# A change to a kernel

A Trainium2 kernel in raw Bass. Each change is traced through the code before it is run; then its result is given, and at the end why.

## The inputs

From the reference program:

~~~python
kernel_name = 'mk_gnn_preln_d4_gnn_r32_31c411'
~~~

The reference program's inputs, by name, type and shape:

~~~text
x: float32 [256, 512]
src: int32 [8192]
dst: int32 [8192]
edge_attr_20: float32 [8192, 20]
edge_attr_3: float32 [8192, 3]
edge_attr_64: float32 [8192, 64]
edge_type_8: int32 [8192]
edge_weight: float32 [8192]
L0_gnn_W: float32 [512, 512]
L0_gnn_b: float32 [512]
L1_gnn_W: float32 [512, 512]
L1_gnn_a_src: float32 [8, 64]
L1_gnn_a_dst: float32 [8, 64]
L1_gnn_et_emb: float32 [8, 8]
L1_gnn_ln_gamma: float32 [512]
L1_gnn_ln_beta: float32 [512]
L2_gnn_W_in2f_s: float32 [128, 128]
L2_gnn_W_in2f_v: float32 [128, 128]
L2_gnn_Wf1: float32 [20, 128]
L2_gnn_bf1: float32 [128]
L2_gnn_Wf2: float32 [128, 768]
L2_gnn_bf2: float32 [768]
L2_gnn_W1_s: float32 [256, 128]
L2_gnn_W1_v: float32 [256, 128]
L2_gnn_W2_s: float32 [128, 128]
L2_gnn_W2_v: float32 [128, 128]
L3_gnn_W1: float32 [1088, 512]
L3_gnn_b1: float32 [512]
L3_gnn_W2: float32 [512, 512]
L3_gnn_b2: float32 [512]
L3_gnn_W3: float32 [1024, 512]
L3_gnn_b3: float32 [512]
L3_gnn_W4: float32 [512, 512]
L3_gnn_b4: float32 [512]
L3_gnn_gamma: float32 [512]
L3_gnn_beta: float32 [512]
~~~

## The kernel

This version passes the check below. Parts that the changes do not touch are left out, as marked.

~~~python
from contextlib import ExitStack
import numpy as np
import concourse.bass as bass
from concourse import mybir
F32 = mybir.dt.float32
F32R = mybir.dt.float32r
BF16 = mybir.dt.bfloat16
I32 = mybir.dt.int32
U8 = mybir.dt.uint8
ALU = mybir.AluOpType
ACT = mybir.ActivationFunctionType
AX = mybir.AxisListType.X
P = 128
# ... lines 14 to 16 left out
C = 512
KC = C // P
T = E // P
G = 4
GE = G * P
NG = T // G
HD = 8
F = 128
RBF = 20
LN_EPS = 1e-5
LOG2 = float(np.log(2.0))
# ... lines 28 to 34 stand in the diff
NDIG = 32 // DIGIT
NQ = 16
# ... lines 37 to 39 left out
def gnn_stack(nc, d, out, layers=4):
    with ExitStack() as ctx:
        sems = {}
        def sem(name):
            if name not in sems:
                sems[name] = ctx.enter_context(nc.semaphore(name))
            return sems[name]
        def sb(name, shape, dt=F32):
            return ctx.enter_context(nc.sbuf_tensor(name, shape, dt))
# ... lines 49 to 52 left out
        def bank(k, n=1):
            return PS[:, k * BANK:(k + n) * BANK]
        node_row = sb("node_row", [P, N])
        node_col = sb("node_col", [P, NH])
# ... lines 57 to 67 left out
        V = sb("V", [P, 4, C])
# ... lines 69 to 83 left out
        MSG = sb("MSG", [P, 2, 2, 1024], F32R)
        HT_16 = under("HT_16", 4 * KC * GE)
# ... lines 86 to 100 stand in the diff
        part = sb("part", [P, 2 * NH * HD])
# ... lines 102 to 108 stand in the diff
        upper16 = sb("upper16", [P, NQ, HD], BF16)
        Yv = sb("Yv", [P, T, 3])
# ... lines 111 to 128 left out
            names = "abcd"[:len(t.shape) - 1]
            return t[:].rearrange(f"p {' '.join(names)} -> p ({' '.join(names)})")
# ... lines 131 to 137 stand in the diff
        adjT = u(512, NH, N)
        dis = u(1024, NH)
# ... lines 140 to 142 left out
        typ = u(0, 2, CE)[0:HD].bitcast(I32)
# ... lines 144 to 160 left out
        UA = [u(0, 2, C), u(1024, 2, C)]
# ... lines 162 to 172 left out
        LAG = 5
# ... lines 174 to 178 left out
        def l3_units(g, steps, a):
            for m in range(steps):
                if a:
                    yield "a", g * G + m, m
                if l3_tile(g, m) is not None:
                    yield ("b",) + l3_tile(g, m)
        def l3_bank(kind, n, j):
            if kind == "a":
                return bank(j)
            return bank(j) if isinstance(n, int) and n >= T - G else bank(4 + j % 2)
        def l3_scratch(kind, n, j):
            if kind == "a" or isinstance(n, int) and n >= T - G:
                return l3_buf["a"][j]
            return l3_buf["b"][j % 2]
# ... lines 193 to 204 left out
        def _(sp):
# ... lines 206 to 234 left out
            if layers > 1:
                load(sp, WN[:], d["L1_WT"], "L1_W")
            if layers > 1:
                sp.wait_ge(sem("x_done"), 1)
                def types(i, b, wait):
                    c = i * 2 + b
                    if wait:
                        sp.wait_ge(sem("l1a_onehots"), c - 1)
                    sp.dma_start(typ[:, b], d["type_rows"][:, bass.ds(c * CE, CE)]).then_inc(sem(f"in_type{b}"), 16)
                types(0, 0, False)
                types(0, 1, False)
                with sp.Fori(1, NCH // 2) as i:
                    types(i, 0, True)
                    types(i, 1, True)
                sp.wait_ge(sem("l1_esd"), 1)
                load(sp, V[:, 1], row(d["L1_gamma"]), "l1_affine")
                load(sp, V[:, 2], row(d["L1_beta"]), "l1_affine")
            if layers > 2:
# ... lines 253 to 257 left out
                def rbf(i, b, wait):
                    g = i * 2 + b
                    if wait:
                        sp.wait_ge(sem("l2_h_ps"), g - 1)
                    sp.dma_start(fT[:, b], d["ea20T"][:, bass.ds(g * GE, GE)]).then_inc(sem(f"in_rbf{b}"), 16)
                rbf(0, 0, False)
                rbf(0, 1, False)
                with sp.Fori(1, NG // 2) as i:
                    rbf(i, 0, True)
                    rbf(i, 1, True)
            if layers > 3:
                sp.wait_ge(sem("l2_wsplit"), 1)
                sp.wait_ge(sem("l2_h_ps"), NG)
                load(sp, LW[:], d["L3_W1ab"], "L3_W1ab")
                sp.wait_ge(sem("l1_out"), 1)
                load(sp, V[:, 0], row(d["L3_b3"]), "l3_vectors")
                load(sp, V[:, 1], row(d["L3_b4"]), "l3_vectors")
                load(sp, V[:, 2], row(d["L3_gamma"]), "l3_vectors")
                load(sp, V[:, 3], row(d["L3_beta"]), "l3_vectors")
# ... lines 277 to 284 left out
                def feats(g, wait):
                    if wait:
                        sp.wait_ge(sem("l3_ea"), g)
                    for r in range(2):
                        sp.dma_start(ea_raw[64 * r:64 * r + 64, :],
                                     d["ea64T"][:, bass.ds(g * GE, GE)]).then_inc(sem("in_ea"), 16)
                feats(0, False)
                with sp.Fori(1, NG) as g:
                    feats(g, True)
                sp.wait_ge(sem("l3_w2split"), 1)
                load(sp, WN[:], d["L3_W4"], "L3_W4")
                sp.wait_ge(sem("l3_tab_ps"), 2)
                load(sp, LW[:], d["L3_W3"], "L3_W3")
            sp.wait_ge(sem("x_done"), layers)
# ... lines 299 to 301 left out
        def _(pool):
# ... lines 303 to 322 left out
            if layers > 2:
                def both_ends(g, b, wait):
# ... lines 325 to 331 left out
                    for j in range(G):
                        t = g * G + j
                        last = pool.tensor_scalar(EN[:, b, j], node_row[:], src_col[:, t:t + 1], None, ALU.is_equal)
                    last.then_inc(sem("l2_en"), 1)
                for g in range(NG):
                    both_ends(g, g % 2, g >= 2)
        @block.scalar
        def _(act):
            chain = Chain(act, "act_chain")
            act.preload_act_table_set("natural_log_exp_and_others")
            def rsqrt_guess(tag, v, y):
                act.wait_ge(sem("rsqrt_v"), RSQRT.index(tag) + 1)
                chain(act.activation(y, v, ACT.Ln))
                act.activation(y, y, ACT.Exp, scale=-0.5).then_inc(sem("rsqrt_y"), 1)
# ... lines 346 to 362 left out
            def filt_abs(g):
# ... lines 364 to 366 left out
                act.activation(l2_s[0], bank(7), ACT.Abs, bias=bf1[:, 0:1]).then_inc(sem("l2_abs"), 1)
                act.activation(l2_s[1], bank(7), ACT.Relu, bias=bf1[:, 0:1])
            def filt_ln(g):
                act.wait_ge(sem("l2_abs"), g + 1)
                act.activation(l2_s[0], l2_s[0], ACT.Exp, scale=-1.0).then_inc(sem("l2_exp"), 1)
                act.wait_ge(sem("l2_exp"), g + 1)
                act.activation(l2_s[0], l2_s[0], ACT.Ln, bias=1.0).then_inc(sem("l2_ln"), 1)
            if layers > 1:
# ... lines 375 to 380 left out
                act.activation(L[:], L[:], ACT.Exp).then_inc(sem("l1_p"), 1)
# ... lines 382 to 387 left out
                def tile(t, q, free):
# ... lines 389 to 391 left out
                    act.activation(MSG[:, q, 0, 0:C], l1_m[:, q], ACT.Copy).then_inc(sem("l1_hi"), 1)
# ... lines 393 to 397 left out
                            onehots_E(g + 1, 1 - b, not (first and b == 0))
                act.wait_ge(sem("l1_mg_ps"), 1)
                onehots_E(0, 0, False)
                group(0, 0, True, False)
                group(0, 1, False, False)
                with act.Fori(1, NG // 2 - 1) as i:
                    group(i, 0, False, False)
                    group(i, 1, False, False)
                group(NG // 2 - 1, 0, False, False)
                group(NG // 2 - 1, 1, False, True)
                if layers > 2:
# ... lines 409 to 412 left out
            if layers > 2:
# ... lines 414 to 418 left out
                for k in range(NH):
                    act.wait_ge(sem("l2_tab_ps"), k + 1)
                    act.activation(TAB[:, 0, 0, k], bank(5 + k), ACT.Copy,
                                   scale=float(1.0 / np.sqrt(F))).then_inc(sem("l2_tab"), 1)
                def weights(t, q, free):
# ... lines 424 to 426 left out
                    act.activation(l2_w[:, q].rearrange("p a b -> p (a b)"), bank(6), ACT.Copy,
                                   scale=ew[:, bass.ds(t, 1)]).then_inc(sem("l2_w"), 1)
# ... lines 429 to 435 left out
                def outer(t, q, free):
# ... lines 437 to 439 left out
                    for k in range(3):
                        last = act.activation(l2_m[:, q, 2 + k], l2_m[:, q, 8], ACT.Copy,
                                              scale=Yv[:, bass.ds(t, 1), k])
# ... lines 443 to 456 left out
                            filt_ln(g + 1)
                act.wait_ge(sem("in_l2_weights"), 80)
                weights(0, 0, False)
                group(0, 0, True, False)
                group(0, 1, False, False)
                with act.Fori(1, NG // 2 - 1) as i:
                    group(i, 0, False, False)
                    group(i, 1, False, False)
                group(NG // 2 - 1, 0, False, False)
                group(NG // 2 - 1, 1, False, True)
                act.wait_ge(sem("l2_aggT_ps"), 1)
# ... lines 468 to 472 left out
                act.activation(s2[:, 1], bank(4)[:, 0:N], ACT.Relu)
                chain(act.activation(s2[:, 0], s2[:, 0], ACT.Exp, scale=-1.0))
# ... lines 475 to 530 stand in the diff
            def transpose_nodes(tag, src, k0):
                pe.wait_ge(sem("h_ready"), NORMS.index(tag) + 1)
# ... lines 533 to 574 left out
            if layers > 1:
# ... lines 576 to 583 left out
                fl = lambda a: a.rearrange("p a b -> p (a b)")
                for c in range(NCH):
                    pe.wait_ge(sem("l1a_onehots"), c + 1)
# ... lines 587 to 595 left out
                    m.then_inc(sem("l1a_ps"), 1)
                def sums(k):
                    for q in range(NB):
                        pe.wait_ge(sem("l1b_digits"), k * NB + q + 1)
                        for j in range(QT):
                            t = q * QT + j
                            for h in range(NH):
                                m = pe.matmul(bank(h)[:, 0:NQ * HD], EN16[:, t, h * P:(h + 1) * P],
                                              fl(digits[q][:, j]), start=t == 0, stop=t == T - 1)
                        m.then_inc(sem("l1b_sum"), 1)
                def to_edges(out, table):
                    for t in range(T):
                        for h in range(NH):
                            m = pe.matmul(out(t), DT16[h][:, t * P:(t + 1) * P], table[:, h], start=h == 0, stop=h == 1)
                    return m
                with pe.Fori(0, NDIG - 1) as k:
                    sums(k)
                    pe.wait_ge(sem("l1b_dig"), k + 1)
                    to_edges(lambda t: bank(2)[:, t * HD:(t + 1) * HD], dig16).then_inc(sem("l1b_match"), 1)
                sums(NDIG - 1)
                pe.wait_ge(sem("l1_mx"), 1)
# ... lines 617 to 641 left out
                def group(i, b, first, last):
                    g = i * 2 + b
                    for j in range(G):
# ... lines 645 to 648 left out
                        elif not (last and b == 1):
                            pe.wait_ge(sem("l1_st"), g + 2)
                            gather(t + 1, 1 - b, 0, True)
                        if not (begin and j == 0):
                            scatter(t - 1, g if j else g - 1, b if j else 1 - b, (j - 1) % G, begin and j == 1, False)
                group(0, 0, True, False)
                group(0, 1, False, False)
                with pe.Fori(1, NG // 2 - 1) as i:
                    group(i, 0, False, False)
                    group(i, 1, False, False)
                group(NG // 2 - 1, 0, False, False)
                group(NG // 2 - 1, 1, False, True)
                if layers > 2:
                    pe.wait_ge(sem("in_l2_weights"), 80)
                    hidden(0, 0, False)
                scatter(T - 1, NG - 1, 1, G - 1, False, True)
            if layers > 2:
# ... lines 666 to 685 left out
                def weights(t, b, j, free):
# ... lines 687 to 692 left out
                    pe.matmul(bank(6), ones[:], BF2[:], start=False, stop=True).then_inc(sem("l2_w_ps"), 1)
# ... lines 694 to 723 left out
                pe.wait_ge(sem("l2_hid"), 1)
                weights(0, 0, 0, False)
                gather(0, 0, 0, False)
                group(0, 0, True, False)
                group(0, 1, False, False)
                with pe.Fori(1, NG // 2 - 1) as i:
                    group(i, 0, False, False)
                    group(i, 1, False, False)
                group(NG // 2 - 1, 0, False, False)
                group(NG // 2 - 1, 1, False, True)
                scatter(T - 1, NG - 1, 1, G - 1, False, True)
# ... lines 735 to 759 left out
            if layers > 3:
# ... lines 761 to 765 left out
                def edge_in(g, b, m):
# ... lines 767 to 778 left out
                    pe.matmul(bank(m), WEA[:, 1, s], EB[:, b], start=False, stop=True).then_inc(sem("l3a_ps"), 1)
                def edge_hid(n, b, j):
# ... lines 781 to 791 left out
                    pe.matmul(o, ones[:], B2S[:], start=False, stop=True).then_inc(sem("l3b_ps"), 1)
                def scatter(n, b, j):
# ... lines 794 to 799 left out
                    m.then_inc(sem("l3_scat"), 1)
                def body(g, b, steps=G, a=True):
                    for m in range(steps):
                        if m == LAG:
                            pe.wait_ge(sem("in_L3_W3"), 16)
                            pe.wait_ge(sem("l3b_y"), T - G)
                            for h in range(NH):
                                for k in range(KC):
                                    pe.matmul(bank(4 + h), h3T[:, k, h * P:(h + 1) * P], LW[:, k, :],
                                              start=k == 0, stop=False)
                        if a:
                            edge_in(g, b, m)
                        tile = l3_tile(g, m)
                        if tile is not None:
                            edge_hid(tile[0], b if m < LAG - G else 1 - b, tile[1])
                        tile = l3_tile(g, m - 2)
                        if tile is not None:
                            if tile[1] == 0:
                                pe.wait_ge(sem("l3_en"), g)
                            scatter(tile[0], b if m - 2 < LAG - G else 1 - b, tile[1])
                pe.wait_ge(sem("l3_ready"), 1)
                body(0, 0)
                body(1, 1)
                with pe.Fori(1, NG // 2) as i:
                    body(i * 2, 0)
                    body(i * 2 + 1, 1)
                body(NG, 0, steps=LAG + 2, a=False)
                def transpose_any(tag, src, k0):
# ... lines 828 to 842 left out
                for h in range(NH):
                    pe.wait_ge(sem("l3_u"), h + 1)
# ... lines 845 to 853 left out
        def _(dve):
            chain = Chain(dve, "dve_chain")
            tt, ts, stt, cp = dve.tensor_tensor, dve.tensor_scalar, dve.scalar_tensor_tensor, dve.tensor_copy
# ... lines 857 to 864 left out
            def moments(tag, src, counted=False):
# ... lines 866 to 872 left out
                ts(rs[:, 0], mv[:, :, 1], LN_EPS, None, ALU.add).then_inc(sem("rsqrt_v"), 1)
                dve.wait_ge(sem("rsqrt_y"), RSQRT.index(tag) + 1)
                newton(rs[:, 1], rs[:, 0], rs[:, 2])
            def relu_norm(tag):
# ... lines 877 to 880 left out
                ts(Hn[:], Hn[:], 0.0, None, ALU.max).then_inc(sem("h_ready"), 1)
# ... lines 882 to 909 left out
            if layers > 2:
                dve.wait_ge(sem("in_ea3"), 16)
                chain(tt(r_sq, Yv[:], Yv[:], ALU.mult))
                dve.tensor_reduce(r_v, r_sq, AX, ALU.add).then_inc(sem("rsqrt_v"), 1)
            def onehots0(i, k):
                for j in range(2 * G):
                    t = i * 2 * G + j
                    tile = bass.ds(t + k * (T // 2), 1)
                    ts(EN16[:, tile].rearrange("p a b -> p (a b)"), node_row16[:], dst_col[:, tile], None, ALU.is_equal)
                    last = ts(SN16[k][:, bass.ds(t, 1)].rearrange("p a b -> p (a b)"), node_row16[:], src_col[:, tile],
                              None, ALU.is_equal)
                last.then_inc(sem("l0_onehots"), 1)
# ... lines 922 to 928 stand in the diff
            for h in range(NH):
                last = tt(hW[:, h], bank(5 + h), V[:, 0], ALU.add)
            chain(last)
            if layers > 2:
                dve.wait_ge(sem("rsqrt_y"), RSQRT.index("r2") + 1)
                newton(r_y, r_v, r_sq.rearrange("p a b -> p (a b)")[:, 0:T])
                chain(ts(r_y, r_y, Y1, None, ALU.mult))
                chain(tt(Yv[:], Yv[:], r_y.unsqueeze(2).to_broadcast([P, T, 3]), ALU.mult))
# ... lines 937 to 944 left out
            cp(rs[:, 0], bank(2)[:, 0:NH]).then_inc(sem("rsqrt_v"), 1)
# ... lines 946 to 955 left out
            ts(rs[:, 3], rs[:, 0], 0.0, None, ALU.mult).then_inc(sem("x_done"), 1)
            dve.wait_ge(sem("x_done"), 1)
            def filt(g, b):
                dve.wait_ge(sem("l2_ln"), g + 1)
                stt(l2_s[2], l2_s[1], -LOG2, l2_s[0], ALU.add, ALU.add).then_inc(sem("l2_ssp"), 1)
                dve.wait_ge(sem("l2_ssp"), g + 1)
                cp(HT[:, b, 0, 0], l2_s[2]).then_inc(sem("l2_hid_hi"), 1)
                dve.wait_ge(sem("l2_hid_hi"), g + 1)
                tt(HT[:, b, 1, 0], l2_s[2], f(HT[:, b, 0, 0]), ALU.subtract).then_inc(sem("l2_hid"), 1)
            if layers > 1:
                relu_norm("n1")
                dve.wait_ge(sem("rows_cast"), 4)
                for h in range(NH):
                    for c in range(E // 2048):
# ... lines 970 to 980 stand in the diff
                    for w in range(2):
                        last = tt(l1_t[:, w], bank(5 + h), V[:, 1 + w], ALU.mult)
                    chain(last)
                    chain(dve.tensor_reduce(nt[:, :, h], l1_t.rearrange("p n (a b) -> p n a b", a=HD), AX, ALU.add))
                def split3(dst, src, rest):
                    chain(cp(dst(0), src))
                    chain(tt(rest, src, dst(0), ALU.subtract))
                    chain(cp(dst(1), rest))
                    chain(tt(rest, rest, dst(1), ALU.subtract))
                    return cp(dst(2), rest)
                split3(lambda k: NT[:, :, k], nt[:].rearrange("p a b c -> p (a b) c"),
                       part[:].rearrange("p (a b) -> p a b", b=HD)).then_inc(sem("l1_esd"), 1)
                for h in range(NH):
                    last = tt(TAB[:, 0, 1, h], bank(5 + h), f(TAB[:, 0, 0, h]), ALU.subtract)
                last.then_inc(sem("l1_tab"), 1)
                def onehots1(i, b, wait):
                    c = i * 2 + b
                    if wait:
                        dve.wait_ge(sem("l1a_ps"), c - 1)
# ... lines 1000 to 1006 stand in the diff
                    onehots1(i, 0, True)
                    onehots1(i, 1, True)
                def gathered(k):
                    return bank(k, 4).rearrange("p (t w) -> p t w", t=T)[:, :, 0:3 * HD].rearrange(
                        "p t (w h) -> p t h w", w=3)
                dve.wait_ge(sem("l1a_ps"), NCH)
                dve.wait_ge(sem("in_ew"), 16)
                chain(dve.tensor_reduce(L[:], gathered(0), AX, ALU.add))
                chain(dve.tensor_reduce(l1_em, gathered(4), AX, ALU.add))
                chain(stt(L[:], L[:], 0.2, L[:], ALU.mult, ALU.max))
                chain(stt(L[:], l1_em, 1.0, L[:], ALU.add, ALU.mult))
                chain(tt(L[:], L[:], ew[:].unsqueeze(2).to_broadcast([P, T, HD]), ALU.mult))
                chain(ts(v_bits, L[:].rearrange("p a b -> p (a b)"), 0.0, None, ALU.max))
                fl = lambda a: a.rearrange("p a b -> p (a b)")
# ... lines 1021 to 1038 left out
                for k in range(NDIG):
# ... lines 1040 to 1047 left out
                    for q in range(NB):
                        tt(digits[q], masks[q], w16[:, q * QT:(q + 1) * QT].unsqueeze(2).to_broadcast(
                            [P, QT, NQ, HD]), ALU.mult).then_inc(sem("l1b_digits"), 1)
# ... lines 1051 to 1066 left out
                    if k + 1 < NDIG:
                        cp(dig16[:], dig[:, k]).then_inc(sem("l1b_dig"), 1)
# ... lines 1069 to 1071 left out
                split3(lambda k: MX[:, :, k], f(digI[:, 0]),
                       part[:, 0:NH * HD].rearrange("p (a b) -> p a b", a=NH)).then_inc(sem("l1_mx"), 1)
                dve.wait_ge(sem("l1_mg_ps"), 1)
                chain(dve.tensor_reduce(active, gathered(3), AX, ALU.add))
                tt(L[:], L[:], active, ALU.subtract).then_inc(sem("l1_shift"), 1)
                dve.wait_ge(sem("l1_p"), 1)
                split3(lambda k: P24[:, :, k], L[:], active).then_inc(sem("l1_p24"), 1)
                def message(t, b, j, wait):
# ... lines 1080 to 1084 left out
                    tt(l1_m[:, q].rearrange("p (a b) -> p a b", a=HD), bank(4 + q).rearrange("p (a b) -> p a b", a=HD),
                       p, ALU.mult).then_inc(sem("l1_msg"), 1)
                def low(t, q):
                    dve.wait_ge(sem("l1_hi"), t + 1)
                    tt(MSG[:, q, 1, 0:C], l1_m[:, q], f(MSG[:, q, 0, 0:C]), ALU.subtract).then_inc(sem("l1_lo"), 1)
                def group(i, b, first, last):
                    g = i * 2 + b
                    begin = first and b == 0
                    for j in range(G):
                        t = g * G + j
                        message(t, b, j, not (begin and j < 2))
                        if not (begin and j == 0):
                            low(t - 1, (j - 1) % 2)
                group(0, 0, True, False)
                group(0, 1, False, False)
                with dve.Fori(1, NG // 2 - 1) as i:
                    group(i, 0, False, False)
                    group(i, 1, False, False)
                group(NG // 2 - 1, 0, False, False)
                group(NG // 2 - 1, 1, False, True)
                low(T - 1, 1)
                if layers > 2:
                    dve.wait_ge(sem("in_l2_filter"), 48)
                    split(WF2[:, 0], WF2[:, 1], LW[:, 0])
                    chain(cp(BF2[0:1], LW[0:1, 1]))
                    chain(cp(BF2[32:33], LW[32:33, 1]))
                    tt(BF2[32:33], LW[32:33, 1], f(BF2[32:33]), ALU.subtract).then_inc(sem("l2_wsplit"), 1)
# ... lines 1112 to 1125 left out
                affine_norm("n1o", l1_t, V[:, 1], V[:, 2]).then_inc(sem("x_done"), 1)
                dve.wait_ge(sem("x_done"), 2)
                ts(rs[:, 3], rs[:, 0], 0.0, None, ALU.mult).then_inc(sem("l1_out"), 1)
            if layers > 2:
# ... lines 1130 to 1135 left out
                def message(t, q, wait):
# ... lines 1137 to 1142 left out
                    ts(m[:, 1], x[:, 1], y[:, 0:1], None, ALU.mult).then_inc(sem("l2_dot"), 1)
                    dve.wait_ge(sem("l2_w"), t + 1)
                    tt(m[:, 0:9:8], x[:, 0:1].to_broadcast([P, 2, F]), w[:, 0:3:2], ALU.mult).then_inc(sem("l2_sW"), 1)
                    dve.wait_ge(sem("l2_dot"), t * 3 + 1)
                    stt(m[:, 1], x[:, 2], y[:, 1:2], m[:, 1], ALU.mult, ALU.add).then_inc(sem("l2_dot"), 1)
                    tt(m[:, 5:8], x[:, 1:4], w[:, 3:4].to_broadcast([P, 3, F]), ALU.mult)
                    dve.wait_ge(sem("l2_dot"), t * 3 + 2)
                    stt(m[:, 1], x[:, 3], y[:, 2:3], m[:, 1], ALU.mult, ALU.add).then_inc(sem("l2_dot"), 1)
                    dve.wait_ge(sem("l2_dot"), t * 3 + 3)
                    tt(m[:, 1], m[:, 1], w[:, 1], ALU.mult).then_inc(sem("l2_msg"), 1)
                def low(t, q):
                    dve.wait_ge(sem("l2_hi"), t + 1)
                    tt(MSG[:, q, 1], l2_m[:, q, 0:8].rearrange("p a b -> p (a b)"), f(MSG[:, q, 0]),
                       ALU.subtract).then_inc(sem("l2_lo"), 1)
                def group(i, b, first, last):
                    g = i * 2 + b
                    begin = first and b == 0
                    for j in range(G):
                        t = g * G + j
                        message(t, j % 2, not (begin and j < 2))
                        if not (begin and j == 0):
                            low(t - 1, (j - 1) % 2)
                        if j == 2 and not (last and b == 1):
                            filt(g + 1, 1 - b)
                group(0, 0, True, False)
                group(0, 1, False, False)
                with dve.Fori(1, NG // 2 - 1) as i:
                    group(i, 0, False, False)
                    group(i, 1, False, False)
                group(NG // 2 - 1, 0, False, False)
                group(NG // 2 - 1, 1, False, True)
                low(T - 1, 1)
                dve.wait_ge(sem("l2_scat"), T)
                c = 1.0 / float(np.sqrt(2 * F))
                for h in range(NH):
                    a = bank(2 * h, 2).rearrange("p (a b) -> p a b", a=8)
                    for k0, k1, scale in ((0, 1, c * Y0), (1, 2, c / float(np.sqrt(3.0))), (2, 5, c), (5, 8, c * Y0)):
                        last = ts(l2_agg[:, h, k0:k1], a[:, k0:k1], scale, None, ALU.mult)
                    last.then_inc(sem("l2_agg"), 1)
                dve.wait_ge(sem("l2_aggT_ps"), 1)
                cp(aggT[:, 2:6].rearrange("p a b -> p (a b)"), bank(5, 2)).then_inc(sem("l2_aggT"), 1)
# ... lines 1184 to 1187 left out
                stt(SV[:, 0], s2[:, 1], -LOG2, s2[:, 0], ALU.add, ALU.add).then_inc(sem("l2_SV"), 1)
# ... lines 1189 to 1197 left out
                ts(rs[:, 3], rs[:, 0], 0.0, None, ALU.mult).then_inc(sem("l2_out"), 1)
            if layers > 3:
# ... lines 1200 to 1212 left out
                def features(g, b):
                    dve.wait_ge(sem("in_ea"), g * 32 + 32)
                    cp(EA[:, b], ea_raw).then_inc(sem("l3_ea_hi"), 1)
                    dve.wait_ge(sem("l3_ea_hi"), g + 1)
                    tt(EA[64:P, b], ea_raw[64:P], f(EA[64:P, b]), ALU.subtract)
                    cp(EB[0:64, b], ea_raw[0:64]).then_inc(sem("l3_ea"), 1)
# ... lines 1219 to 1224 left out
                    onehot_T(DT, dst_row, b, g).then_inc(sem("l3_onehots"), 1)
                def onehots_E(g, b, wait):
                    if wait:
                        dve.wait_ge(sem("l3_scat"), g * G - G)
                    onehot_E(dst_col, b, g).then_inc(sem("l3_en"), 1)
                onehots(0, 0, False)
                onehots_D(0, 0)
                for w in range(2):
                    for h in range(NH):
# ... lines 1234 to 1302 stand in the diff
                last.then_inc(sem("l3_agg"), 1)
                dve.wait_ge(sem("in_l3_vectors"), 64)
                for h in range(NH):
# ... lines 1306 to 1325 stand in the diff
                    chain(tt(UA[1][:, h], bank(2 + h), Hn[:, h], ALU.add))
                    last = dve.bn_stats(stats[:, h], UA[1][:, h])
                chain(last)
                affine_norm("n3o", UA[1], V[:, 2], V[:, 3], counted=True).then_inc(sem("x_done"), 1)
_INS = {
    "x": lambda a: a["x"].reshape(NH, P, C).transpose(1, 0, 2),
    "idx_cols": lambda a: np.stack([a["src"].reshape(T, P).T, a["dst"].reshape(T, P).T], 1),
    "idx_rows": lambda a: np.stack([a["src"], a["dst"]]),
# ... lines 1334 to 1379 left out
~~~

## The check

Each version is built for the chip and then run in the instruction-level simulator with its race detector on. The run must end, and the outputs must be finite and agree with the reference within bounds. A version can fail by a data race, a semaphore race, a deadlock, NaN or inf, wrong values, a read of memory that it has not written, or a refusal by the build. The simulator fills memory that was never written with NaN and refuses most reads of bytes that still belong to an earlier tile.

## Change 1, to the kernel above

~~~diff
--- before.py
+++ after.py
@@ -28,7 +28,6 @@
 Y0 = float(1.0 / np.sqrt(4.0 * np.pi))
 Y1 = float(np.sqrt(3.0 / (4.0 * np.pi)))
 BANK = 512
-CLAMP = 2.0 ** 30
 CE = 1024
 NCH = E // CE
 DIGIT = 8
@@ -86,15 +85,15 @@
         HT = sb("HT", [P, 2, 2, KC, GE], F32R)
         WF2_32 = under("WF2_32", 2 * C, F32)
         WF2 = sb("WF2", [P, 2, C], F32R)
-        BF2 = sb("BF2", [64, C], F32R)
+        BF2 = sb("BF2", [P, C], F32R)
         W2S_16 = under("W2S_16", 2 * KC * C)
         W2S = sb("W2S", [P, 2, KC, C], F32R)
-        B2S = sb("B2S", [64, C], F32R)
+        B2S = sb("B2S", [P, C], F32R)
         WEA = sb("WEA", [P, 2, C], F32R)
         EA = sb("EA", [P, 2, GE], F32R)
         EB_16 = under("EB_16", 2 * GE)
         EB = sb("EB", [P, 2, GE], F32R)
-        ones = sb("ones", [64, P], F32R)
+        ones = sb("ones", [P, P], F32R)
         L = sb("L", [P, T, HD])
         NT = sb("NT", [P, 2 * NH, 3, HD], BF16)
         MX = sb("MX", [P, NH, 3, HD], BF16)
@@ -102,7 +101,7 @@
         dig = sb("dig", [P, NDIG, NH, HD])
         digI = sb("digI", [P, NDIG, NH, HD], I32)
         dig16 = sb("dig16", [P, NH, HD], BF16)
-        EMB = sb("EMB", [HD, 3, HD], BF16)
+        EMB = sb("EMB", [P, 3, HD], BF16)
         emb = sb("emb", [HD, HD])
         node_row16 = sb("node_row16", [P, N], BF16)
         upper = sb("upper", [P, NQ, HD])
@@ -131,7 +130,7 @@
         EN16 = HT_16[:].rearrange("p (t n) -> p t n", t=T)
         DT16 = [MSG_16, flat(LW).bitcast(BF16)]
         ST16 = ST_16[:].rearrange("p (s h e) -> p s h e", s=2, h=NH)
-        T8 = EB_16[0:HD].rearrange("p (s e) -> p s e", s=2)
+        T8 = EB_16[:].rearrange("p (s e) -> p s e", s=2)
         SN16 = [t[:, 0:T // 2 * N].rearrange("p (t n) -> p t n", t=T // 2) for t in (TAB_16, W2S_16)]
         P24 = TAB_16[:, 4 * NH * C:4 * NH * C + 3 * T * HD].rearrange(
             "p (t w h) -> p t w h", t=T, w=3)
@@ -475,56 +474,45 @@
                 act.activation(s2[:, 0], s2[:, 0], ACT.Ln, bias=1.0).then_inc(sem("l2_S_ln"), 1)
             if layers > 3:
                 norm("n3")
+                act.preload_act_table_set("mish")
                 transposed("n3", 3, h3T)
                 for w in range(2):
                     act.wait_ge(sem("l3_tab_ps"), w + 1)
                     for h in range(NH):
                         act.activation(TAB[:, w, 0, h], bank((5, 1)[w] + h), ACT.Copy).then_inc(sem("l3_tab_hi"), 1)
-                def start(kind, n, j):
+                def activated(kind, n, j, p):
                     act.wait_ge(sem(f"l3{kind}_ps"), n + 1)
+                    early = isinstance(n, int)
+                    if kind == "a":
+                        hi, used = HT[:, p, 0, j], "l3b_ps"
+                        count = None if early and n < 2 * G else n - j - G
+                    else:
+                        hi, used = MSG[:, j // 2, 0, j % 2 * C:(j % 2 + 1) * C], "l3_scat"
+                        count = None if early and n < G else n + 1 - G
+                    if count is not None:
+                        act.wait_ge(sem(used), count)
+                    x = l3_bank(kind, n, j)
+                    act.activation(hi, x, ACT.Mish).then_inc(sem(f"l3{kind}_hi"), 1)
                     ring = G if kind == "a" else 2
-                    if kind == "b" and isinstance(n, int) and n >= T - G:
+                    if kind == "b" and early and n >= T - G:
                         act.wait_ge(sem("l3a_lo"), T)
-                    elif not (isinstance(n, int) and n < ring):
+                    elif not (early and n < ring):
                         act.wait_ge(sem(f"l3{kind}_lo"), n + 1 - ring)
-                    act.activation(l3_scratch(kind, n, j), l3_bank(kind, n, j), ACT.Exp).then_inc(sem(f"l3{kind}_exp"), 1)
-                def square(kind, n, j):
-                    act.wait_ge(sem(f"l3{kind}_min"), n + 1)
-                    act.activation(l3_scratch(kind, n, j), l3_scratch(kind, n, j), ACT.Square,
-                                   bias=1.0).then_inc(sem(f"l3{kind}_sq"), 1)
-                def log(kind, n, j):
-                    act.wait_ge(sem(f"l3{kind}_sq"), n + 1)
-                    act.activation(l3_scratch(kind, n, j), l3_scratch(kind, n, j), ACT.Ln, bias=0.5,
-                                   scale=0.5).then_inc(sem(f"l3{kind}_ln"), 1)
-                def quotient(kind, n, j):
-                    act.wait_ge(sem(f"l3{kind}_ln"), n + 1)
-                    act.activation(l3_scratch(kind, n, j), l3_scratch(kind, n, j), ACT.Exp,
-                                   scale=-1.0).then_inc(sem(f"l3{kind}_q"), 1)
-                fl = lambda a: a.rearrange("p a b -> p (a b)")
-                def body(g, prev, steps=G, a=True):
-                    for unit in l3_units(g, steps, a):
-                        start(*unit)
-                        if prev:
-                            log(*prev)
-                        square(*unit)
-                        if prev:
-                            quotient(*prev)
-                        prev = unit
-                    return prev
-                prev = body(0, None)
-                prev = body(1, prev)
-                with act.Fori(2, NG) as g:
-                    body(g, ("b", g * G - 1 - LAG, (-1 - LAG) % G))
-                prev = body(NG, ("b", NG * G - 1 - LAG, (-1 - LAG) % G), steps=LAG, a=False)
-                log(*prev)
-                quotient(*prev)
+                    act.activation(l3_scratch(kind, n, j), x, ACT.Mish).then_inc(sem(f"l3{kind}_y"), 1)
+                def body(g, p, steps=G, a=True):
+                    for kind, n, j in l3_units(g, steps, a):
+                        activated(kind, n, j, p)
+                body(0, 0)
+                body(1, 1)
+                with act.Fori(1, NG // 2) as i:
+                    body(i * 2, 0)
+                    body(i * 2 + 1, 1)
+                body(NG, 0, steps=LAG, a=False)
                 transposed("n3a", 0, hT)
                 for h in range(NH):
-                    act.wait_ge(sem("l3_u_min"), h + 1)
-                    chain(act.activation(UA[1][:, h], UA[1][:, h], ACT.Exp))
-                    chain(act.activation(UA[1][:, h], UA[1][:, h], ACT.Square, bias=1.0))
-                    chain(act.activation(UA[1][:, h], UA[1][:, h], ACT.Ln, bias=0.5, scale=0.5))
-                    act.activation(UA[1][:, h], UA[1][:, h], ACT.Exp, scale=-1.0).then_inc(sem("l3_u_q"), 1)
+                    act.wait_ge(sem("l3_u_x"), h + 1)
+                    act.activation(UA[0][:, h], UA[0][:, h], ACT.Mish).then_inc(sem("l3_u"), 1)
+                act.preload_act_table_set("natural_log_exp_and_others")
                 norm("n3o")
         @block.tensor
         def _(pe):
@@ -922,7 +910,7 @@
             for k in range(2):
                 with dve.Fori(0, NG // 4) as i:
                     onehots0(i, k)
-            for a, v in ((ones, 1.0), (BF2, 0.0), (B2S, 0.0), (WEA, 0.0), (EB, 1.0)):
+            for a, v in ((ones, 1.0), (BF2, 0.0), (B2S, 0.0), (WEA, 0.0)):
                 chain(dve.memset(f(a[:]), v))
             dve.wait_ge(sem("l0_hW_ps"), 1)
             dve.wait_ge(sem("in_L0_b"), 16)
@@ -970,11 +958,13 @@
                         e = slice(c * 2048, (c + 1) * 2048)
                         ts(DT16[h][:, e], dst_row[:, e], node_col[:, h:h + 1], None, ALU.is_equal)
                 dve.wait_ge(sem("in_l1_vectors"), 48)
-                chain(cp(EMB[:, 0], emb[:]))
-                chain(tt(part[0:HD, 0:HD], emb[:], EMB[:, 0], ALU.subtract))
-                chain(cp(EMB[:, 1], part[0:HD, 0:HD]))
-                chain(tt(part[0:HD, 0:HD], part[0:HD, 0:HD], EMB[:, 1], ALU.subtract))
-                chain(cp(EMB[:, 2], part[0:HD, 0:HD]))
+                chain(dve.memset(EMB[:], 0.0))
+                chain(dve.memset(T8, 0.0))
+                chain(cp(EMB[0:HD, 0], emb[:]))
+                chain(tt(part[0:HD, 0:HD], emb[:], EMB[0:HD, 0], ALU.subtract))
+                chain(cp(EMB[0:HD, 1], part[0:HD, 0:HD]))
+                chain(tt(part[0:HD, 0:HD], part[0:HD, 0:HD], EMB[0:HD, 1], ALU.subtract))
+                chain(cp(EMB[0:HD, 2], part[0:HD, 0:HD]))
                 dve.wait_ge(sem("l1_h_ps"), 1)
                 for h in range(NH):
                     dve.wait_ge(sem("l1_tab_hi"), h + 1)
@@ -1000,7 +990,7 @@
                     for h in range(NH):
                         ts(ST16[:, b, h], src_row[:, bass.ds(c * CE, CE)], node_col[:, h:h + 1], None, ALU.is_equal)
                     dve.wait_ge(sem(f"in_type{b}"), i * 16 + 16)
-                    ts(T8[:, b], typ[:, b], node_col[0:HD, 0:1], None, ALU.is_equal).then_inc(sem("l1a_onehots"), 1)
+                    ts(T8[0:HD, b], typ[:, b], node_col[0:HD, 0:1], None, ALU.is_equal).then_inc(sem("l1a_onehots"), 1)
                 onehots1(0, 0, False)
                 onehots1(0, 1, False)
                 with dve.Fori(1, NCH // 2) as i:
@@ -1234,69 +1224,34 @@
                         dve.wait_ge(sem("l3_tab_hi"), w * NH + h + 1)
                         last = tt(TAB[:, w, 1, h], bank((5, 1)[w] + h), f(TAB[:, w, 0, h]), ALU.subtract)
                 last.then_inc(sem("l3_ready"), 1)
-                def clamp(kind, n, j):
-                    buf = l3_scratch(kind, n, j)
-                    dve.wait_ge(sem(f"l3{kind}_exp"), n + 1)
-                    ts(buf, buf, CLAMP, None, ALU.min).then_inc(sem(f"l3{kind}_min"), 1)
-                def mish(kind, n, j):
-                    buf, x = l3_scratch(kind, n, j), l3_bank(kind, n, j)
-                    dve.wait_ge(sem(f"l3{kind}_q"), n + 1)
-                    stt(buf, buf, 1.0, x, ALU.subtract, ALU.mult, reverse0=True).then_inc(sem(f"l3{kind}_y"), 1)
-                def parts(kind, n, j, p):
-                    early = isinstance(n, int)
+                def low(kind, n, j, p):
                     if kind == "a":
-                        buf, used = l3_scratch(kind, n, j), "l3b_ps"
                         hi, lo = HT[:, p, 0, j], HT[:, p, 1, j]
-                        count = None if early and n < 2 * G else n - j - G
                     else:
-                        buf, used = l3_scratch(kind, n, j), "l3_scat"
-                        s = slice(j % 2 * C, (j % 2 + 1) * C)
-                        hi, lo = MSG[:, j // 2, 0, s], MSG[:, j // 2, 1, s]
-                        count = None if early and n < G else n + 1 - G
-                    if count is not None:
-                        dve.wait_ge(sem(used), count)
+                        c = slice(j % 2 * C, (j % 2 + 1) * C)
+                        hi, lo = MSG[:, j // 2, 0, c], MSG[:, j // 2, 1, c]
+                    dve.wait_ge(sem(f"l3{kind}_hi"), n + 1)
                     dve.wait_ge(sem(f"l3{kind}_y"), n + 1)
-                    cp(hi, buf).then_inc(sem(f"l3{kind}_hi"), 1)
-                    dve.wait_ge(sem(f"l3{kind}_hi"), n + 1)
-                    tt(lo, buf, f(hi), ALU.subtract).then_inc(sem(f"l3{kind}_lo"), 1)
-                fl = lambda a: a.rearrange("p a b -> p (a b)")
-                def body(g, p, behind, nxt=True):
+                    tt(lo, l3_scratch(kind, n, j), f(hi), ALU.subtract).then_inc(sem(f"l3{kind}_lo"), 1)
+                def body(g, p, nxt=True):
                     early = isinstance(g, int) and g < 2
-                    for unit in l3_units(g, G, True):
-                        old = behind[0] if len(behind) == 2 else None
-                        if old:
-                            mish(*old[0])
-                        clamp(*unit)
-                        if old:
-                            parts(*old[0], old[1])
-                        behind = (behind + ((unit, p),))[-2:]
-                        if nxt and unit[0] == "a" and unit[2] == 0:
+                    for kind, n, j in l3_units(g, G, True):
+                        low(kind, n, j, p)
+                        if nxt and kind == "a" and j == 0:
                             onehots(g + 1, 1 - p, not (isinstance(g, int) and g == 0))
-                        if nxt and unit[0] == "a" and unit[2] == 1:
+                        if nxt and kind == "a" and j == 1:
                             onehots_D(g + 1, 1 - p)
-                        if unit[0] == "a" and unit[2] == G - 1:
+                        if kind == "a" and j == G - 1:
                             onehots_E(g, p, not early)
-                    return behind
-                before = lambda g, p: ((("a", g * G - 1, G - 1), p), (("b", g * G - 1 - LAG, (-1 - LAG) % G), p))
-                behind = body(0, 0, ())
-                behind = body(1, 1, behind)
-                behind = body(2, 0, behind)
-                body(3, 1, behind)
-                with dve.Fori(2, NG // 2 - 1) as i:
-                    body(i * 2, 0, before(i * 2, 1))
-                    body(i * 2 + 1, 1, before(i * 2 + 1, 0))
-                body(NG - 2, 0, before(NG - 2, 1))
-                body(NG - 1, 1, before(NG - 1, 0), nxt=False)
-                (old, p), (prev, _) = before(NG, 1)
-                mish(*old)
-                parts(*old, p)
-                for unit in l3_units(NG, LAG, False):
-                    clamp(*unit)
-                    mish(*prev)
-                    parts(*prev, 0)
-                    prev = unit
-                mish(*prev)
-                parts(*prev, 0)
+                body(0, 0)
+                body(1, 1)
+                with dve.Fori(1, NG // 2 - 1) as i:
+                    body(i * 2, 0)
+                    body(i * 2 + 1, 1)
+                body(NG - 2, 0)
+                body(NG - 1, 1, nxt=False)
+                for kind, n, j in l3_units(NG, LAG, False):
+                    low(kind, n, j, 0)
                 dve.wait_ge(sem("l3_scat"), T)
                 for h in range(NH):
                     last = cp(agg3[:, h], bank(6 + h))
@@ -1306,20 +1261,13 @@
                     tt(Hn[:, h], Hn[:, h], V[:, 1], ALU.add)
                 def bias(h):
                     dve.wait_ge(sem("l3_u_ps"), h + 1)
-                    chain(tt(UA[0][:, h], bank(4 + h), V[:, 0], ALU.add))
-                    ts(UA[1][:, h], UA[0][:, h], float(np.log(CLAMP)), None, ALU.min).then_inc(sem("l3_u_min"), 1)
-                def mish_u(h):
-                    dve.wait_ge(sem("l3_u_q"), h + 1)
-                    stt(UA[0][:, h], UA[1][:, h], 1.0, UA[0][:, h], ALU.subtract, ALU.mult,
-                        reverse0=True).then_inc(sem("l3_u"), 1)
+                    tt(UA[0][:, h], bank(4 + h), V[:, 0], ALU.add).then_inc(sem("l3_u_x"), 1)
                 def turned_u(h):
                     dve.wait_ge(sem("turned_ps"), 2 * TURNS.index("n3u") + h + 1)
                     cp(hT[:, :, h * P:(h + 1) * P], bank(h).rearrange("p (a b) -> p a b", a=KC)).then_inc(sem("turned"), 1)
                 bias(0)
-                mish_u(0)
                 bias(1)
                 turned_u(0)
-                mish_u(1)
                 turned_u(1)
                 for h in range(NH):
                     dve.wait_ge(sem("l3_out_ps"), h + 1)
~~~

### Trace

1. The hunks in order.
 - `CLAMP` is removed.
 - `BF2`, `B2S`, `ones` and `EMB` grow to P partitions.
 - `T8` becomes all partitions of `EB_16` instead of `[0:HD]`.
 - The ACT layer 3 pipeline `start/square/log/quotient` becomes `activated`, with two `ACT.Mish` reads of one bank. It touches `HT`, `MSG`, `l3_scratch` and the semaphores `_ps/_hi/_lo/_y`, `l3b_ps` and `l3_scat`. Table preloads are added, and the node part uses `l3_u_x`/`l3_u`.
 - The layer 0 memset list loses `(EB, 1.0)`.
 - Layer 1 gains `dve.memset(EMB[:], 0.0)` and `dve.memset(T8, 0.0)`. `EMB` and `T8` writes are narrowed to `[0:HD]`.
 - DVE layer 3 `clamp/mish/parts` becomes `low`, and the bodies lose their lag.
 - The node end loses `mish_u` and the clamp.

2. Space and shapes. Fewer partitions still reserve the bytes on all 128, so `[64, C]` to `[P, C]` adds nothing per partition. `ones`, `BF2`, `B2S` are zeroed or set whole by `dve.memset(f(a[:]), v)`, so the new rows 64..127 hold 1, 0 and 0. `pe.matmul(bank(6), ones[:], BF2[:], ...)` now contracts 128 rows, and the added rows add 1*0. This closes.

3. `EMB` and `T8`: are rows 8..127 written before PE reads them? Both memsets are chained ahead of `cp(EMB[0:HD, 0], emb[:])` and of `onehots1`. The left-out PE reads either stay at 8 rows or see zeros on both sides. Either way the sum is unchanged.

4. How wide is `EB_16`? `HT_16` is declared with `4 * KC * GE` = 8192, exactly the fp32 count of `HT`. `WF2_32` also gives `2 * C` beside `WF2`'s 2*C words. The number is thus in 4-byte words. `EB_16` has 1024 words, 2048 bf16, which is `s=2` times `CE=1024`, matching `T8[:, b]`. So `T8` covers the full 4096 bytes of every partition of `EB`.

5. `EB` contents before the change. Layer 0 sets all of it to 1.0. Layer 1 overwrites rows 0..7 through `T8`. Layer 3 writes `cp(EB[0:64, b], ea_raw[0:64])`. Rows 64..127 therefore kept 1.0 up to `pe.matmul(bank(m), WEA[:, 1, s], EB[:, b], ...)`, which reads all 128 rows.

6. `EB` contents after. No 1.0 is written by any printed line. `dve.memset(T8, 0.0)` puts zero bits on all 128 partitions of both halves. `features(0, 0)`, a middle `features(g, b)` and the last one write rows 0..63 only. At edge_in for tile 0, tile 32 or T-1, rows 64..127 are 0.0: written, so neither NaN nor an unwritten read.

7. Do those rows matter? `WEA` was memset to 0.0 first, then filled in left-out lines. Its half 0 pairs with `EA`, whose rows 0..63 take the high part and rows 64..127 the low part `ea_raw[64:P] - f(EA[64:P])`. Half 1 pairs rows 0..63 with the high features again. The constant 1.0 in rows 64..127 is then the natural carrier of the first-layer bias of the edge MLP, as `ones`/`BF2` carries one in rows 0 and 32. No other printed matmul or DVE/ACT line adds a b1 before the activation: `activated` has no bias operand. The lines that fill `WEA` are left out, so whether they reset `EB[64:P]` cannot be seen. The diff adds no such write, and the old code needed none.

8. ACT/DVE counts in layer 3: can the wait `n - j - G` block? For n = gG it asks `l3b_ps` = (g-1)G, that is, tiles through gG-G-1 = gG-5. PE in body g issues `edge_in(g,b,0)` and then `edge_hid` of tile gG-5. That tile needs `a` results of group g-2 and a `b` bank freed at tile gG-7, which ACT has passed. PE reaches it without ACT's unit gG, so no cycle appears. First trips g=0,1 have count None.

9. For `b`, tile n = gG+m-5 asks `l3_scat` = n-3, tiles through n-4. PE has issued the scatter of n-3 at the step before, so the count arrives once DVE has done `low` for n-3. DVE does so before it meets unit n. `onehots_E(g)` asks (g-1)G; PE gives it at step 2, from `b_lo` of gG-5, which DVE did at step 0 of body g. This runs on.

10. Scratch: unit n reuses a buffer after `_lo` reaches n+1-ring: 4 for `a`, 2 for `b`. In body NG, tile T-5 uses `b[1]`. Tiles T-4..T-1 use `a` buffers after `l3a_lo` = T. DVE `low` waits for both `_hi` and `_y` before it reads, covering both activations. The PSUM bank's last read is now the second Mish, which carries `_y`. The bank's two reads are on ACT's strict FIFO, the second one signalling. No race is found.

11. Node end: `UA[0]` is written with `l3_u_x`, then ACT works in place and signals `l3_u`. DVE's `bias(1)` needs `l3_u_ps` 2. The PE lines between are left out, though the old order also completed that before `turned_u`'s second half.

12. Tables: Copy is in every set per the Trainium skill's ScalarE page, so `transposed` survives under `"mish"`. The `natural_log_exp_and_others` set is reloaded before `norm("n3o")`. The Trainium skill does not say that a Mish function or a set of that name exists, a residual build risk. Without the clamp, Mish of large x depends on the saturation cubic, which is finite for finite x.

13. Weighing. The synchronisation closes. The one deterministic suspicion is the constant 1.0 in `EB[64:P]`: its memset is gone and `memset(T8, 0.0)` puts zeros there, with PE still reading those rows. If the bias lives in `WEA[64:, 1]`, every edge pre-activation in layer 3 lacks it, finite but wrong. The unseen filling lines and possibly small biases leave some chance of a pass. The forecast is wrong values.

Verdict before the run: it gives wrong values (chance of passing: 32 in 100).

### Result

The version read memory that it had not written, or went out of bounds.

~~~text
RuntimeError: Attempt to read data for sbuf tensor EB (id: 47) accessed memory that's potentially conflicting with
  - EB_16 (line 49, 
~~~

## Trying a fix

The message, cut after `line 49,`, names a read of `EB` over bytes that may still belong to `EB_16`. Both tensors cover the same 1024 words per partition. Before the change, `memset` wrote all of `EB` in layer 0 and `T8` then took rows 0..7 only, which `cp(EB[0:64, b], ea_raw[0:64])` reclaimed. The added `dve.memset(T8, 0.0)` takes all 128 rows for `EB_16`, and the layer 0 fill of `EB` is gone. In layer 3 only rows 0..63 are rewritten, while `edge_in` reads `EB[:, b]` whole, rows 64..127 included. A repair must write 1.0 to those rows through `EB` after the last read of `T8`. Restoring the old list entry would come too early. The wait for `l1a_ps` at `NCH` marks that point and keeps the wide `T8`.

~~~diff
--- before.py
+++ after.py
@@ -1001,4 +1001,5 @@
                         "p t (w h) -> p t h w", w=3)
                 dve.wait_ge(sem("l1a_ps"), NCH)
+                chain(dve.memset(f(EB[64:P]), 1.0))
                 dve.wait_ge(sem("in_ew"), 16)
                 chain(dve.tensor_reduce(L[:], gathered(0), AX, ALU.add))
~~~

The fill follows the last chunk's matmuls by the wait on `l1a_ps`, and its chain orders it before the layer 3 signals to PE. Rows 64..127 belong to `EB` again and hold 1.0 as before; rows 0..63 come from `features`. No space and no named count changes. The risks are a left-out later use of `EB_16`, unlikely since those rows used to survive, and a fault behind this one in the new Mish pipeline. A pass is more likely than not. Chance of passing: 77 in 100.

The patched version passed the check.

The run confirms the cause. The patch cures the fault: it gives rows 64..127 back to `EB` and restores their 1.0; it was not run on a chip. It keeps the wide `T8` and puts back the fill of `EB` for rows 64..127 alone. "A repair must write 1.0" was not tested as to the value, and it says too much: going back to `EB_16[0:HD]` with the layer 0 fill of `EB` would also leave those rows with `EB`, at the cost of the wide `T8` (not run). That `T8` is last read before `l1a_ps` reaches `NCH` rests on left-out PE lines.

## Why change 1 failed

The deciding rule comes from the check: most reads of bytes that still belong to an earlier tensor are refused, whatever finite value they hold, and the matmul's read of `EB[:, b]` is one of them. In the passing kernel `T8` was `EB_16[0:HD]`, so rows 64..127 were never written under the other name. A chip has no such ownership and would read 0.0 where 1.0 stood. Whether that harms the result depends on `WEA[64:P, 1]`, whose filling is not printed (not run).

The trace in hindsight. Step 6 went wrong. It found that rows 64..127 hold the zeros of `memset(T8, 0.0)` and closed with "written, so neither NaN nor an unwritten read". It assumed that bytes written under any name may be read under every name, and the refusal stops the run before any output is compared. Step 13 therefore ranked wrong values first.

The value fault of steps 5 to 7, the lost 1.0, is real as a change of bytes. Its effect on results was not run alone, and the patched version does not have it.

Step 9 has a slip. The count n-3 is met by scatters through tile n-4, so it does not need DVE's `low` for n-3. The conclusion of no cycle there stands.

To carry over. When a view of a tensor that shares storage with another is widened or newly memset, list which rows are rewritten under the other name before the next read that takes them in. Finite bytes under the wrong name are still refused by this check in most reads, and the old contents are lost as well.
